# A change to a kernel

A Trainium2 kernel in raw Bass. Each change is traced through the code before it is run; then its result is given, and at the end why.

## The inputs

The reference program's inputs, by name, type and shape:

~~~text
x: float32 [64, 64, 16, 16]
L0_conv_gamma1: float32 [64]
L0_conv_beta1: float32 [64]
L0_conv_w1: float32 [64, 64, 3, 3]
L0_conv_gamma2: float32 [64]
L0_conv_beta2: float32 [64]
L0_conv_w2: float32 [64, 64, 3, 3]
L0_conv_pat: int32 [3, 3]
L0_ffn_router_w: float32 [8, 64]
L0_ffn_w1: float32 [8, 682, 64]
L0_ffn_w2: float32 [8, 64, 682]
L0_ffn_w3: float32 [8, 682, 64]
~~~

## The kernel

This version passes the check below. Parts that the changes do not touch are left out, as marked.

~~~python
from contextlib import ExitStack
import concourse.bass as bass
from concourse import mybir
ALU = mybir.AluOpType
ACT = mybir.ActivationFunctionType
AX = mybir.AxisListType
F32 = mybir.dt.float32
F32R = mybir.dt.float32r
BF16 = mybir.dt.bfloat16
I32 = mybir.dt.int32
ROUND = 1.5 * 2.0 ** 23
LEVELS = 15.0
NOT_CHOSEN = -1e30
def conv_moe_kernel(nc, x, gamma1, beta1, w1, gamma2, beta2, w2, pat, router_w, ew1, ew2, ew3, out):
    N, C, H, W = x.shape
    E, HID, _ = ew1.shape
    HW = H * W
    HALF = N // 2
    S = 512
    IMG = S // HW
    NS = HALF * HW // S
    G = S // 128
    GH = 2 * G
    NP = NS // 2
    GP = 2 * GH
    TOK = N * HW
    TAPS = 9
    ROW = C + 2
    T = 512
    TH = T // 2
    REG = TOK + T
    DUMMY = E * REG
    SNAPS = (4, 6, 8, 10, 12, 14, NS)
    FULL = [(2 * TOK * n // NS - E * (T - 1)) // T // 2 * 2 for n in SNAPS]
    AHEAD = SNAPS[0] + 2
    NF = FULL[-1]
    NH = ((2 * TOK - NF * T) // TH + E - 1 + 1) // 2 * 2
    NT = NF + NH // 2
    NPAD = E * (TH // 128)
    HT = HID // 128
    HR = HID - HT * 128
    KT = HT + 1
    WST = (2 * HT + 1) * 128
    LV = len(SNAPS)
    TAIL3 = 64
    assert NS == 16 and C == 64 and E == 8 and KT == 6 and HR <= 64 and NT % 2 == 0 and NPAD % 4 == 0
# ... lines 47 to 51 left out
    w2sc = nc.dram_tensor("expert_w2", [E * 128, KT * C], F32).ap()
    with ExitStack() as ctx:
        def sb(name, shape, dt=F32):
            return ctx.enter_context(nc.sbuf_tensor(name, shape, dt))
        def sem(name):
            return ctx.enter_context(nc.semaphore(name))
        bank = [ctx.enter_context(nc.psum_tensor(f"bank{i}", [128, 512], F32)) for i in range(8)]
# ... lines 59 to 63 left out
        before = sb("before", [128, 128], BF16)
        ident_bf = sb("ident_bf", [128, 128], BF16)
# ... lines 66 to 75 left out
        xb = sb("x_all", [128, NS * S])
        yb = sb("y_and_rows", [128, NS * GH * ROW])
        rows_all = yb[:, :].rearrange("p (s g r) -> p s g r", s=NS, g=GH)
        cb = sb("conv1_all", [128, NS * S])
        gb = sb("gamma_beta", [128, 4])
        bn = sb("bn_stats", [128, 2, NS, 6])
        mv = sb("bn_mean_var", [128, 2, 2])
        mv2 = sb("bn_moments", [128, 2, 2])
        bt = sb("bn_tmp", [128, 2, 4])
        aff = sb("bn_affine", [128, 2, 2])
        wc = sb("conv_w", [C, 2, C * TAPS])
        wmax = sb("conv_w_max", [C, 2])
# ... lines 88 to 95 stand in the diff
        qpad = [sb(f"quant_padded{u}", [128, IMG, H + 2, W + 2], BF16) for u in range(2)]
        sq = sb("squares", [128, 2, S])
        wide = sb("rstd_wide", [128, GP, C])
        st = sb("stats", [128, 4, GP])
        x1 = [sb(f"x1_{u}", [128, S]) for u in range(2)]
        rows = [sb(f"rows_now{u}", [128, GH * ROW]) for u in range(2)]
        slot_f = sb("slot_f", [128, 2, GP])
        slot_all = sb("slot_all", [128, NS, 2 * GH], I32)
        slot = [sb(f"slot_now{u}", [128, 2 * GH], I32) for u in range(2)]
# ... lines 105 to 109 left out
        lg = sb("logits", [128, NS, GH, E])
        top2 = sb("second_minus_first", [128, NS, GH])
# ... lines 112 to 115 left out
        mm = sb("route_pref", [128, GP])
# ... lines 117 to 120 left out
        bases = sb("base_by_pair", [128, NP, E])
        counts = sb("base_by_level", [128, LV, E])
        gate = sb("gates", [128, 2, NS, GH])
        gsum = sb("gate_sum", [128, NS, GH])
# ... lines 125 to 130 left out
        tmap = sb("tile_map", [1, 4, 128], I32)
        padf = sb("pad_slot_f", [128, TH // 128, E])
        padi = sb("pad_slot", [128, TH // 128, E], I32)
        pads = [sb(f"pad_now{u}", [128, 1], I32) for u in range(2)]
        wr = sb("w13_rows", [128, 2, HT, C])
        wt = sb("w13_tail", [128, C])
        wr2 = sb("w2_rows", [C, HID])
        wsp = sb("w13_split", [128, 2 * HT + 1, 2, C], F32R)
        wstk = sb("w13_stacked", [128, WST], F32R)
        w2s = sb("w2_stacked", [128, KT, C])
        wbuf = [[sb(f"w13_{u}", [128, WST], F32R)[:, :] for u in range(2)]]
        w2buf = [[sb(f"w2_{u}", [128, KT, C])[:, :, :] for u in range(2)]]
        wbuf.append([wsp[:, :, :, :].rearrange("p t d c -> p (t d c)"), wstk[:, :]])
        w2buf.append([yb[:, u * KT * C:(u + 1) * KT * C].rearrange("p (k c) -> p k c", k=KT) for u in range(2)])
        free = [0]
        def carve(*shape):
            n = 1
            for d in shape:
                n *= d
            v = cb[:, free[0]:free[0] + n]
            free[0] += n
            assert free[0] <= NS * S
            if len(shape) == 1:
                return v
            names = "abc"[:len(shape)]
            return v.rearrange(f"p ({' '.join(names)}) -> p {' '.join(names)}",
                               **{names[i]: shape[i] for i in range(1, len(shape))})
# ... lines 158 to 164 stand in the diff
        dest_all = sb("dest_all", [128, NT, 4], I32)
        destc = [sb(f"dest_now{u}", [128, 4], I32) for u in range(2)]
        xT = [[sb(f"xT_{p}_{u}", [128, T], F32R) for u in range(2)] for p in ("hi_lo", "lo_hi")]
        RING = 4
        yk = [[yb[:, (RING * k + v) * GP * C:(RING * k + v + 1) * GP * C] for v in range(RING)] for k in range(2)]
        x_in = [sem(f"x_in{u}") for u in range(2)]
        small_in = sem("small_in")
        gb_in = sem("gamma_beta_in")
        const_p = sem("const_pool")
        const_v = sem("const_vector")
        zero_p = sem("zeroed_pool")
# ... lines 176 to 183 left out
        y_rdy = sem("y_ready")
        x_res = sem("x_plus_y_done")
        staged = sem("rows_staged")
        th_rdy = sem("tanh_ready")
        wm_rdy = sem("wmax_ready")
        wmt_rdy = sem("wmax_turned")
# ... lines 190 to 196 stand in the diff
        agg_rdy = sem("moments_ready")
        pr_rdy = sem("moments_paired")
        bsd_rdy = sem("bn_sd_ready")
# ... lines 200 to 205 stand in the diff
        c1_rdy = sem("conv1_copied")
        x1_rdy = sem("x1_ready")
        x1_kept = sem("x1_kept")
        rT_rdy = sem("rows_turned")
        lg_rdy = sem("logits_ready")
# ... lines 211 to 239 left out
        xt_rdy = sem("xT_ready")
        xt_sb = sem("xT_copied")
# ... lines 242 to 244 left out
        mul_rdy = sem("hidden_ready")
        w2_rdy = sem("w2_done")
        y_sb = sem("y_copied")
        ro_rdy = sem("rows_out_ready")
        yr_sb = sem("y_rows_ready")
# ... lines 250 to 262 left out
        def stripe(t, s):
            return t[:, bass.ds(s * S, S)]
# ... lines 265 to 279 left out
        def pairs(eng, step):
            step(0, first=True)
            with eng.Fori(1, NP - 2) as p:
                step(p)
            step(NP - 2, last=2)
            step(NP - 1, last=1)
        def tiles(eng, tile):
            tile(0, 0, (0, 0, 0), first=True)
# ... lines 288 to 296 left out
            with eng.Fori(NF // 2, NT // 2 - 1) as pair_:
                j = 2 * pair_
                tile(j, 0, (1, 1, 1))
                tile(j + 1, 1, (1, 1, 1))
# ... lines 301 to 307 stand in the diff
            return bank[6 + b % 2]
        cen_ps, bc_ps, var_ps = [bank[0:2], bank[2:4]], bank[4:6], bank[6:8]
        wmt_ps, wma_ps = bank[5][0:2, 0:C], bank[5][0:C, C:C + 2]
        sqs = [sq[:, :, :], cb[:, 0:2 * S].rearrange("p (u n) -> p u n", u=2)]
        rT_ps, lg_ps, pos_ps = bank[2:4], bank[4][:, 0:GP * E], bank[5][:, 0:(GP + 1) * E]
        fin_ps = [bank[0:2], bank[2:4]]
        def gate_of(k, p):
            return gate[:, k, bass.ds(2 * p, 2), :].rearrange("p a g -> p (a g)").unsqueeze(2).broadcast_to([128, GP, C])
        NSMALL = 2 + 1 + 1
        block = ctx.enter_context(nc.Block())
        @block.sync
        def _(sp):
            for p in range(NP):
                if p >= 2:
                    sp.wait_ge(x_in[p % 2], 32 * (p // 2))
                for h in range(2):
                    sp.dma_start(xb[64 * h:64 * h + 64, 2 * S * p:2 * S * (p + 1)]
                                 .rearrange("c (i p) -> c i p", i=2 * IMG), xv[h, p]).then_inc(x_in[p % 2], 16)
# ... lines 326 to 332 stand in the diff
                    sp.dma_start(gb[64 * h:64 * h + 64, k:k + 1],
                                 v.rearrange("(c a) -> c a", a=1)).then_inc(gb_in, 16)
            sp.wait_ge(const_v, 1)
            sp.dma_start(xs[DUMMY:DUMMY + TH, :].rearrange("(p g) c -> p g c", g=2),
                         pad_rows[:]).then_inc(dummy_out, 16)
            sp.wait_ge(w_zero, 1)
            def weights_in(e):
                for k, w in enumerate((ew1, ew3)):
                    we = w.rearrange("e h c -> e (h c)")
                    sp.dma_start(wr[:, k, :, :].rearrange("p t c -> p (t c)"),
                                 we[bass.ds(e, 1), 0:HT * 128 * C].rearrange("a (p n) -> (a p) n", p=128)
                                 ).then_inc(w_in, 16)
                    sp.dma_start(wt[TAIL3 * k:TAIL3 * k + HR, :],
                                 we[bass.ds(e, 1), HT * 128 * C:HID * C].rearrange("a (p n) -> (a p) n", p=HR)
                                 ).then_inc(w_in, 16)
            def weights2_in(e):
                sp.dma_start(wr2[:], ew2[bass.ds(e, 1), :, :].rearrange("a c h -> (a c) h")).then_inc(w2_in, 16)
            def weights_out(e):
                sp.dma_start(wsc[bass.ds(e * 128, 128), :], wstk[:].bitcast(F32)).then_inc(w_out, 16)
                sp.dma_start(w2sc[bass.ds(e * 128, 128), :], w2s[:].rearrange("p k c -> p (k c)")).then_inc(w_out, 16)
            weights_in(0)
            weights2_in(0)
            with sp.Fori(0, E - 1) as e:
                sp.wait_ge(ws_rdy, 2 * e + 2)
                weights_in(e + 1)
                sp.wait_ge(wt_sb, 4 * e + 4)
                weights2_in(e + 1)
                weights_out(e)
            sp.wait_ge(wt_sb, 4 * E)
            weights_out(E - 1)
            sp.wait_ge(dummy_out, 16)
            sp.wait_ge(tmap_rdy, 1)
            sp.wait_ge(w_out, 32 * E)
            def scattered(stripes):
                for u in range(2):
                    sp.wait_ge(scat[u], 16 * 2 * GH * (stripes // 2))
            def load_rows(j, u, two=0):
                sp.wait_ge(split_rdy, j + 1)
                n = T >> two
                for i in range(1 + two):
                    at = tmap[0:1, two, bass.ds(2 * j - 2 * NF + i if two else j, 1)]
                    src = sp.value_load(at, min_val=0, max_val=DUMMY if two else DUMMY - T)
                    sp.dma_start(xrow[u][:, 2 * i:2 * i + n // 128, :],
                                 xs[bass.ds(src, n), :].rearrange("(p g) c -> p g c", g=n // 128)
                                 ).then_inc(xr_in[i][u], 16)
            def load_weights(j, u, two=0, first=False):
                for i in range(1 + two):
                    at = tmap[0:1, 2 + two, bass.ds(2 * j - 2 * NF + i if two else j, 1)]
                    exp = sp.value_load(at, min_val=0, max_val=(E - 1) * 128)
                    if not first and i == 0:
                        sp.wait_ge(h1_rdy, KT * j - KT)
                    sp.dma_start(wbuf[i][u].bitcast(F32), wsc[bass.ds(exp, 128), :]).then_inc(wt_in[i][u], 16)
                    if not first and i == 0:
                        sp.wait_ge(w2_rdy, KT // 2 * j - KT // 2 + 2)
                    sp.dma_start(w2buf[i][u].rearrange("p k c -> p (k c)"), w2sc[bass.ds(exp, 128), :]
                                 ).then_inc(wt_in[i][u], 16)
            scattered(SNAPS[0])
            for u in range(2):
                load_rows(u, u)
                load_weights(u, u, first=True)
            for u in range(2):
                load_rows(2 + u, u)
            for level in range(LV):
                if level:
                    scattered(SNAPS[level])
                with sp.Fori(FULL[level - 1] // 2 - 1 if level else 1, FULL[level] // 2 - 1) as pair_:
# ... lines 399 to 402 left out
            sp.wait_ge(tmap_rdy, 2)
            for u in range(2):
                sp.wait_ge(pad_out[u], 16 * NPAD // 2)
            for u in range(2):
                load_weights(NF - 2 + u, u)
                load_rows(NF + u, u, two=1)
            with sp.Fori(NF // 2, NT // 2 - 1) as pair_:
                j = 2 * pair_
                for u in range(2):
                    load_weights(j + u, u, two=1)
                    load_rows(j + u + 2, u, two=1)
            for u in range(2):
                load_weights(NT - 2 + u, u, two=1)
            for u in range(2):
                sp.wait_ge(y_out[u], 64 * (NT // 2))
            def results(p, v):
                sp.wait_ge(fin_rdy, 2 * p + 2)
                for k in range(2):
                    sp.dma_start(yk[k][v].rearrange("q (i n) -> q i n", i=2),
                                 yout[bass.ds(p * 4 * S + k * TOK, 4 * S), :]
                                 .rearrange("(i q g) c -> q i (g c)", i=2, g=GH)).then_inc(yk_in[v], 16)
            with sp.Fori(0, NP // RING) as turn:
                for v in range(RING):
                    results(RING * turn + v, v)
            sp.wait_ge(o_out, 32 * NP)
        @block.gpsimd
        def _(pool):
            def made(ins, n=[0]):
                n[0] += 1
                ins.then_inc(p_step, 1)
                pool.wait_ge(p_step, n[0])
            made(nc.gpsimd.memset(ident[:], 0.0))
            made(nc.gpsimd.affine_select(out=ident[:], in_=ident[:], compare_op=ALU.not_equal, fill=1.0,
                                         base=0, pattern=[[-1, 128]], channel_multiplier=1))
            made(nc.gpsimd.tensor_copy(ident_bf[:], ident[:]))
            made(nc.gpsimd.memset(before[:], 1.0))
            made(nc.gpsimd.affine_select(out=before[:], in_=before[:], compare_op=ALU.is_gt, fill=0.0,
                                         base=0, pattern=[[1, 128]], channel_multiplier=-1))
            iota = lambda t, pattern, base, cm: made(nc.gpsimd.iota(t, pattern=pattern, base=base,
# ... lines 442 to 446 left out
            iota(pad_off[:], [[128, TH // 128], [0, E]], 0, 1)
            iota(token0[:], [[2 * S, 2], [1, GH]], 0, GH)
            made(nc.gpsimd.memset(ones_bf[:], 1.0))
            pool.sem_inc(const_p, 1)
# ... lines 451 to 457 stand in the diff
                wait_apart(pool, slot_rdy, s + 1)
                if not isinstance(s, int) or s >= 2:
                    wait_apart(pool, scat[u], (s - u) * 128)
                nc.gpsimd.tensor_copy(rows[u][:], rows_all[:, bass.ds(s, 1)].rearrange("p a g r -> p (a g r)"))
# ... lines 462 to 479 left out
            def scatter_y(j, u):
                wait_apart(pool, yr_sb, j + 3)
# ... lines 482 to 499 left out
            late = NS - AHEAD
# ... lines 501 to 525 left out
            with pool.Fori(0, NP // RING) as turn:
# ... lines 527 to 529 left out
        def _(act):
# ... lines 531 to 533 left out
            act.wait_ge(small_in, 16 * NSMALL)
            nc.scalar.activation(wc[:], wc[:], ACT.Tanh).then_inc(th_rdy, 1)
            def square(p):
                v = p % 2
                for u in range(2):
# ... lines 539 to 543 left out
                    nc.scalar.activation(stripe(yb, s), cen_ps[v][u][:], ACT.Copy).then_inc(y_cen, 1)
# ... lines 545 to 547 left out
            def levels(n):
                if n == 0:
                    act.wait_ge(wrec_rdy, 1)
                    for k in range(2):
                        ins = nc.scalar.activation(wc[:, k, :], wc[:, k, :], ACT.Copy, bias=0.5, scale=wrec[:, k:k + 1])
                elif n == 1:
                    act.wait_ge(wq_rdy, 1)
                    ins = nc.scalar.activation(wc[:], wc[:], ACT.Copy, bias=ROUND, scale=LEVELS)
# ... lines 556 to 577 stand in the diff
                                     bias=aff[:, l, 1:2], scale=aff[:, l, 0:1]).then_inc(q_rdy, 1)
            def keep_conv1(s, u):
                act.wait_ge(cv_rdy, s + 3)
                nc.scalar.activation(stripe(cb, s), conv_ps[u][:], ACT.Copy).then_inc(c1_rdy, 1)
            act.wait_ge(bva_rdy, 1)
            nc.scalar.activation(bt[:, 0, 1:2], bt[:, 0, 0:1], ACT.Sqrt).then_inc(bsd_rdy, 1)
            act.wait_ge(aff_rdy, 1)
            pipelined(act, lambda s, u: affine(0, s, u), keep_conv1, NS)
            act.wait_ge(bva_rdy, 2)
            nc.scalar.activation(bt[:, 1, 1:2], bt[:, 1, 0:1], ACT.Sqrt).then_inc(bsd_rdy, 1)
            act.wait_ge(aff_rdy, 2)
            def squares(p):
                for u in range(2):
                    s = 2 * p + u
                    act.wait_ge(x1_rdy, s + 3)
                    nc.scalar.activation(stripe(xb, s), x1[u][:], ACT.Copy).then_inc(x1_kept, 1)
# ... lines 594 to 596 left out
            def route(p, first=False, last=0):
                act.wait_ge(rsd_rdy, 2 * p + 1)
                nc.scalar.activation(st[:, 1, :], st[:, 0, :], ACT.Sqrt).then_inc(rsd_rdy, 1)
                if not last:
                    for u in range(2):
                        affine(1, 2 * p + 4 + u, u)
                if not first:
                    wait_apart(act, w_out, 32 * p)
                for b in range(3):
                    n = min(512, WST - 512 * b)
                    act.wait_ge(wt_ps, 4 * p + b + 1)
                    nc.scalar.activation(wstk[:, 512 * b:512 * b + n], w_bank(b)[:, 0:n],
                                         ACT.Copy).then_inc(wt_sb, 1)
                act.wait_ge(wt_ps, 4 * p + 4)
                nc.scalar.activation(w2s[:, 0:HT, :].rearrange("p k c -> p (k c)"), w_bank(3)[:, 0:HT * C],
                                     ACT.Copy)
                nc.scalar.activation(w2s[0:HR, HT, :], w_bank(3)[0:HR, HT * C:KT * C],
                                     ACT.Copy).then_inc(wt_sb, 1)
                if last != 1:
# ... lines 616 to 620 left out
            act.wait_ge(ex_go, 1)
            nc.scalar.activation(lg[:], lg[:], ACT.Exp).then_inc(ex_rdy, 1)
            nc.scalar.activation(top2[:], top2[:], ACT.Exp).then_inc(ex_rdy, 1)
            nc.scalar.activation(silu_first[:], half_col[:, 0:1], ACT.Silu)
            def silu(j, k):
# ... lines 626 to 638 stand in the diff
                nc.scalar.activation(ysb[u], y_ps[:], ACT.Copy).then_inc(y_sb, 1)
# ... lines 640 to 659 stand in the diff
                act.wait_ge(o_rdy, 2 * p + 6)
                for h in range(2):
                    act.dma_start(outv[h, bass.ds(p, 1)].rearrange("a c i p -> (a c) i p"),
                                  xb[64 * h:64 * h + 64, bass.ds(2 * S * p, 2 * S)]
                                  .rearrange("c (i p) -> c i p", i=2 * IMG)).then_inc(o_out, 16)
            with act.Fori(0, NP) as p:
                store(p)
        @block.vector
        def _(dve):
# ... lines 669 to 688 left out
            for s_ in (qp_rdy, x1_rdy, split_rdy, yr_sb):
                dve.sem_inc(s_, 2)
            dve.sem_inc(mul_rdy, 3)
            for s_ in (rn_rdy, ch_rdy, y_rdy):
# ... lines 693 to 713 left out
            V.tensor_reduce(wmax[:], wc[:], AX.X, ALU.max, apply_absolute_value=True).then_inc(wm_rdy, 1)
# ... lines 715 to 720 left out
            V.tensor_copy(wmax_spread[:], wmax_row[:].broadcast_to([2, C])).then_inc(wmr_rdy, 1)
# ... lines 722 to 733 left out
            def spread(p):
# ... lines 735 to 738 left out
                V.tensor_copy(wide[:], st[:, 2, :].unsqueeze(2).broadcast_to([128, GP, C])).then_inc(rstd_rdy, 1)
                c.end()
            def norm(p, u):
                s = 2 * p + u
                dve.wait_ge(bc_rdy, s + 3)
                dve.wait_ge(y_cen, s + 1)
                V.tensor_tensor(stripe(yb, s), stripe(yb, s), bc_ps[u][:], ALU.mult).then_inc(y_rdy, 1)
            def stats0(p):
# ... lines 747 to 753 stand in the diff
            V.reciprocal(wrec[:], wrec[:]).then_inc(wrec_rdy, 1)
            spread(0)
            for p in range(1, NP):
                variance(p)
                norm(p - 1, 0)
                spread(p)
                norm(p - 1, 1)
                stats0(p - 1)
# ... lines 762 to 777 stand in the diff
            def batch_norm(l, of):
                one(V.bn_aggr(mv[:, l, :], bn[:, l].rearrange("p s n -> p (s n)")))
                V.tensor_copy(mv2[:, l, 0:1], mv[:, l, 0:1])
                V.scalar_tensor_tensor(mv2[:, l, 1:2], mv[:, l, 0:1], mv[:, l, 0:1], mv[:, l, 1:2],
# ... lines 782 to 785 left out
                one(V.tensor_copy(mv[:, l, :], bank[6][:, 0:2]))
# ... lines 787 to 795 left out
                one(V.tensor_scalar(t[:, 2:3], t[:, 2:3], gb[:, 2 * l:2 * l + 1], LEVELS * of, ALU.mult, ALU.mult))
                V.tensor_copy(aff[:, l, 0:1], t[:, 2:3])
                one(V.tensor_tensor(t[:, 3:4], mean, t[:, 2:3], ALU.mult))
                V.scalar_tensor_tensor(aff[:, l, 1:2], gb[:, 2 * l + 1:2 * l + 2], LEVELS, t[:, 3:4],
                                       ALU.mult, ALU.subtract).then_inc(aff_rdy, 1)
            q_chain = chain("vector_quant")
            def quant_round(l, s, u):
                dve.wait_ge(q_rdy, s + l * NS + 1)
                V.tensor_scalar(qt[u][:], qt[u][:], LEVELS, ROUND, ALU.min, ALU.add).then_inc(q_chain.sem, 1)
            def quant_pad(l, s, u):
                dve.wait_ge(q_chain.sem, s + l * NS + 1)
                dve.wait_ge(cv_rdy, s + l * NS + 1)
# ... lines 808 to 814 left out
            def stats1(s, u):
                dve.wait_ge(c1_rdy, s + 3)
                c = b_chain.begin(s, 1)
                c(V.bn_stats(bn[:, 1, bass.ds(s, 1), :].rearrange("p a n -> p (a n)"), stripe(cb, s)))
# ... lines 819 to 821 left out
            pipelined(dve, lambda s, u: quantise(0, s, u),
                      lambda s, u: None if isinstance(s, int) and s == 0 else stats1(s - 1, 1 - u), NS)
            stats1(NS - 1, 1)
            batch_norm(1, 1.0 / (LEVELS * LEVELS))
            r_chain = chain("vector_route")
            def add_conv(p, u):
                s = 2 * p + u
                dve.wait_ge(cv_rdy, s + NS + 3)
                dve.wait_ge(x_res, NS)
                dve.wait_ge(x1_kept, s + 1)
                dve.wait_ge(lg_rdy, p + 1)
                V.scalar_tensor_tensor(x1[u][:], conv_ps[u][:], 1.0 / (LEVELS * LEVELS), stripe(xb, s),
# ... lines 834 to 837 left out
            def route(p, first=False, last=0):
                c = r_chain.begin(p, 21)
                wideof = lambda a, n: a.unsqueeze(2).broadcast_to([128, a.shape[1], n])
# ... lines 841 to 843 left out
                def high():
                    dve.wait_ge(w_in, 64 * p + 64)
                    V.tensor_copy(wsp[:, 0:2 * HT, 0, :], wr_)
                    V.tensor_copy(wsp[:, 2 * HT, 0, :], wt[:]).then_inc(ws_rdy, 1)
                def low(n):
                    def work():
                        dve.wait_ge(ws_rdy, 2 * p + 1)
                        a = slice(4 * n, min(4 * n + 4, 2 * HT))
                        ins = V.tensor_tensor(wsp[:, a, 1, :], wr_[:, a], wsp[:, a, 0, :].bitcast(F32), ALU.subtract)
                        if 4 * n + 4 >= 2 * HT:
                            V.tensor_tensor(wsp[:, 2 * HT, 1, :], wt[:], wsp[:, 2 * HT, 0, :].bitcast(F32), ALU.subtract
                                            ).then_inc(ws_rdy, 1)
                    return work
                def norm_rows(u):
                    def work():
                        rows_s = rows_all[:, bass.ds(2 * p + u, 1)].rearrange("p a g r -> p (a g) r")
                        ins = V.tensor_tensor(rows_s[:, :, 0:C], rT_ps[u][:].rearrange("p (g c) -> p g c", c=C),
# ... lines 861 to 864 left out
                next_conv = [lambda u=u: add_conv(p + 1, u) if last != 1 else None for u in range(2)]
                quant = [lambda f=f, u=u: f(1, 2 * p + 4 + u, u) if not last else None
                         for f in (quant_round, quant_pad) for u in range(2)]
                assert 2 * HT <= 12
# ... lines 869 to 881 left out
                c(V.tensor_reduce(mm[:], rb[:], AX.X, ALU.max), next_conv[1])
                c(V.tensor_tensor(oh[:, 0], rb[:], wideof(mm[:], E), ALU.is_equal),
                  lambda: V.tensor_copy(rows_p[:, :, C + 1], mm[:]))
# ... lines 885 to 889 left out
                c(V.tensor_reduce(mm[:], rb[:], AX.X, ALU.max))
                c(V.tensor_tensor(oh[:, 1], rb[:], wideof(mm[:], E), ALU.is_equal))
# ... lines 892 to 895 left out
                c(V.tensor_tensor(pos[:], pos_ps.rearrange("p (g e) -> p g e", e=E),
                                  base[:].unsqueeze(1).broadcast_to([128, GP + 1, E]), ALU.add))
                c(V.tensor_tensor(rk[:], oh[:], pos[:, 0:GP, :].unsqueeze(1).broadcast_to([128, 2, GP, E]), ALU.mult),
# ... lines 899 to 911 left out
            V.memset(mm[:], 0.0).then_inc(ex_go, 1)
# ... lines 913 to 921 left out
            one(V.tensor_scalar(tmp, cnt, -(T / 2 - 0.5), 1.0 / T, ALU.add, ALU.mult))
# ... lines 923 to 937 left out
            def place(a_, in_t, less_, n_of, start, rows_, reg, exps, col):
# ... lines 939 to 941 left out
                one(V.scalar_tensor_tensor(a_, a_, float(rows_), start, ALU.mult, ALU.add))
# ... lines 943 to 949 left out
            one(V.tensor_scalar(begin, begin, float(T), None, ALU.mult))
            place(flat(a), flat(in_), flat(tmp), flat(tiles_of), flat(begin), T, flat(region[:]),
                  flat(expert_no[:]), 0)
            V.tensor_copy(twide[:, 0, :], tcol[:, 2:3].broadcast_to([128, 128])).then_inc(map_rdy, 1)
            dve.wait_ge(mapT_rdy, 1)
            V.tensor_scalar(expert_of[:, 0, :], bank[5][:, 128:256], -1.0, float(E), ALU.mult, ALU.add)
            V.tensor_copy(tmap[:, 0, :], bank[5][0:1, 0:128])
            V.tensor_scalar(tmap[:, 2, :], bank[5][0:1, 128:256], 128.0, None, ALU.mult).then_inc(tmap_rdy, 1)
            rest, first, nh, ah, inh, less = (th[:, k] for k in range(6))
            one(V.tensor_scalar(first, tmp[:, LV - 1, :], float(NF), 0.0, ALU.add, ALU.max))
            one(V.tensor_tensor(first, first, tiles_of[:, LV - 1, :], ALU.min))
            one(V.scalar_tensor_tensor(first, first, float(T), begin[:, LV - 1, :], ALU.mult, ALU.add))
            one(V.tensor_tensor(rest, cnt[:, LV - 1, :], first, ALU.subtract))
# ... lines 963 to 965 left out
            place(ah, inh, less, nh, first, TH, region[:, 0, :], expert_no[:, 0, :], 1)
            one(V.tensor_scalar(tcol[:, 4:5], tcol[:, 4:5], -float(DUMMY), float(DUMMY), ALU.mult, ALU.add))
            V.tensor_tensor(tcol[:, 1:2], tcol[:, 1:2], tcol[:, 4:5], ALU.add)
            V.tensor_copy(twide[:, 1, :], tcol[:, 3:4].broadcast_to([128, 128])).then_inc(map_rdy, 1)
            dve.wait_ge(mapT_rdy, 2)
            V.tensor_scalar(expert_of[:, 1, :], bank[5][:, 384:512], -1.0, float(E), ALU.mult, ALU.add)
            V.tensor_copy(tmap[:, 1, :], bank[5][0:1, 256:384])
            V.tensor_scalar(tmap[:, 3, :], bank[5][0:1, 384:512], 128.0, None, ALU.mult).then_inc(tmap_rdy, 1)
            d_chain = chain("vector_split")
            def split(j, u, two=0):
                c = d_chain.begin(j, 2)
                dve.wait_ge(xr_in[0][u], (j - u) * 8 + 16)
                if two:
                    dve.wait_ge(xr_in[1][u], (j - NF - u) * 8 + 16)
                if not isinstance(j, int) or j >= 2:
                    dve.wait_ge(xt_rdy, j - 1)
                xr = xrow[u][:, :, 0:C]
                n = 4 >> two
                for i in range(1 + two):
                    at = bass.ds(2 * j - 2 * NF + i if two else j, 1)
                    ins = V.tensor_scalar(second[u][:, n * i:n * i + n], xrow[u][:, n * i:n * i + n, C + 1],
                                          expert_of[:, two, at], float(TOK), ALU.not_equal, ALU.mult)
# ... lines 988 to 993 left out
            def hidden(j, u, k):
                n = KT * j + k
                m = 128 if k < HT else HR
                dve.wait_ge(silu_rdy, n + 1)
                if k < HT:
                    dve.wait_ge(h3_rdy, HT * j + k + 1)
# ... lines 1000 to 1007 stand in the diff
                    dve.wait_ge(y_out[u], (j - u) * 32)
                V.tensor_copy(destc[u][:], dest_all[:, bass.ds(j, 1), :].rearrange("p a g -> p (a g)"))
# ... lines 1010 to 1028 stand in the diff
            dve.wait_ge(ex_rdy, 2)
            one(V.tensor_reduce(gsum[:], lg[:], AX.X, ALU.add))
            one(V.reciprocal(g0, gsum[:]))
            one(V.tensor_tensor(g1, top2[:], g0, ALU.mult))
            one(V.scalar_tensor_tensor(gsum[:], g0, 1e-9, g1, ALU.add, ALU.add))
            one(V.reciprocal(gsum[:], gsum[:]))
            for k in range(2):
                ins = V.tensor_tensor(gate[:, k], gate[:, k], gsum[:], ALU.mult)
# ... lines 1037 to 1042 left out
            def add(p, v):
                for u in range(2):
                    s = 2 * p + u
                    dve.wait_ge(fin_rdy, s + 9)
                    V.tensor_tensor(stripe(xb, s), stripe(xb, s), fin_ps[v % 2][u][:], ALU.add).then_inc(o_rdy, 1)
# ... lines 1048 to 1051 left out
            with dve.Fori(0, NP // RING) as turn:
# ... lines 1053 to 1059 left out
        def _(pe):
            mm = nc.tensor.matmul
            pe.sem_inc(fin_rdy, 8)
            for s_ in (bc_rdy, cv_rdy, w2_rdy, ro_rdy):
# ... lines 1064 to 1068 left out
            def centred(p):
                for u in range(2):
# ... lines 1071 to 1074 left out
                    mm(cen_ps[p % 2][u][:], centre[:], stripe(xb, s), start=True, stop=True).then_inc(cen_rdy, 1)
            def var(p):
                pe.wait_ge(sq_rdy, 2 * p + 2)
                for g in range(2 * G):
                    ins = mm(var_ps[p % 2][:, 2 * g:2 * g + 2],
# ... lines 1080 to 1082 left out
            def spread(p):
                pe.wait_ge(rstd_rdy, p + 1)
                for u in range(2):
                    if p >= 1:
                        pe.wait_ge(y_rdy, 2 * p + u)
                    for g in range(G):
                        ins = nc.tensor.transpose(bc_ps[u][:, 128 * g:128 * g + 128],
                                                  wide[:].rearrange("p g c -> p (g c)")[:, S * u + 128 * g:S * u + 128 * g + 128],
                                                  ident[:])
                    ins.then_inc(bc_rdy, 1)
            centred(0)
            centred(1)
            pe.wait_ge(wm_rdy, 1)
            mm(wmt_ps, wmax[:], ident[0:C, 0:C], start=True, stop=True).then_inc(wmt_rdy, 1)
# ... lines 1097 to 1119 stand in the diff
            def conv(l, s, u):
                pe.wait_ge(qp_rdy, s + l * NS + 3)
                if l == 0:
                    pe.wait_ge(c1_rdy, s + 1)
                else:
                    pe.wait_ge(x1_rdy, s + 1)
                for t in range(TAPS):
                    ky, kx = divmod(t, 3)
                    ins = mm(conv_ps[u][:], wblk[:, l, t, :], qpad[u][:, :, ky:ky + H, kx:kx + W],
                             start=t == 0, stop=t == TAPS - 1)
                ins.then_inc(cv_rdy, 1)
            pair_up(0)
            pipelined(pe, lambda s, u: conv(0, s, u), lambda s, u: None, NS)
            pair_up(1)
            pe.wait_ge(rwt_rdy, 1)
            def turn_rows(p):
                pe.wait_ge(rn_rdy, p + 1)
                for u in range(2):
                    pe.wait_ge(x1_rdy, 2 * p + u + 3)
                    for g in range(G):
                        ins = mm(rT_ps[u][:, 128 * g:128 * g + 128], x1[u][:, 128 * g:128 * g + 128],
                                 centre[:], start=True, stop=True)
                    ins.then_inc(rT_rdy, 1)
                for u in range(2):
                    for g in range(G):
                        ins = mm(lg_ps[:, 16 * (G * u + g):16 * (G * u + g) + 16], x1[u][:, 128 * g:128 * g + 128],
# ... lines 1146 to 1150 left out
            def stack_weights(p):
                pe.wait_ge(ws_rdy, 2 * p + 2)
                for b in range(3):
                    if b == 2:
                        pe.wait_ge(wt_sb, 4 * p + 1)
                    for t in range(4 * b, min(4 * b + 4, 2 * HT + 1)):
# ... lines 1157 to 1161 left out
                w2v = wr2[:, 0:HT * 128].rearrange("c (p t) -> c t p", t=HT)
                for t in range(HT):
                    nc.tensor.transpose(w_bank(3)[:, C * t:C * t + C], w2v[:, t, :], ident[0:C, 0:C])
                nc.tensor.transpose(w_bank(3)[0:HR, C * HT:C * KT], wr2[:, HT * 128:HID],
                                    ident[0:C, 0:C]).then_inc(wt_ps, 1)
            def route(p, first=False, last=0):
                stack_weights(p)
                if last != 1:
                    turn_rows(p + 1)
                pe.wait_ge(ch_rdy, p + 2)
                mm(pos_ps, before[:], chosen[:].rearrange("p g e -> p (g e)"), start=True, stop=False)
                for g in range(GP):
                    n = GP - g
                    ins = mm(pos_ps[:, E * (g + 1):E * (GP + 1)].rearrange("p (g e) -> p g e", e=E), ones_bf[:],
                             chosen[:, g, :].unsqueeze(1).broadcast_to([128, n, E]), start=False, stop=g == GP - 1)
                ins.then_inc(pos_rdy, 1)
                if not last:
# ... lines 1179 to 1183 left out
            for i in range(2):
                pe.wait_ge(map_rdy, i + 1)
                mm(bank[5][0:1, 256 * i:256 * i + 128], tcol[:, i:i + 1], ident[:], start=True, stop=True)
                mm(bank[5][:, 256 * i + 128:256 * i + 256], twide[:, i, :], ident[:], start=True, stop=True
                   ).then_inc(mapT_rdy, 1)
# ... lines 1189 to 1195 stand in the diff
                ins.then_inc(xt_rdy, 1)
            def up(j, u, k, two=0):
                n = KT * j + k
                if k == 0:
                    pe.wait_ge(wt_in[0][u], (j - u) * 16 + 32)
                    if two:
                        pe.wait_ge(wt_in[1][u], (j - NF - u) * 16 + 32)
                    pe.wait_ge(xt_sb, j + 1)
                pe.wait_ge(mul_rdy, n + 1)
                if k < HT:
                    parts = ((h1_ps, k, h1_rdy), (h3_ps, HT + k, h3_rdy))
                else:
                    parts = ((h1_ps, 2 * HT, h1_rdy),)
                for ps, c, rdy in parts:
                    for i in range(1 + two):
                        rows_ = slice(TH * i, TH * i + (T >> two))
                        for p in range(2):
                            ins = mm(ps[k % 3][:, rows_], wbuf[i][u][:, 128 * c:128 * c + 128], xT[p][u][:, rows_],
                                     start=p == 0, stop=p == 1)
                    ins.then_inc(rdy, 1)
            def down(j, u, k, two=0):
                if k == 0:
                    pe.wait_ge(y_sb, j + 1)
                wait_apart(pe, mul_rdy, KT * j + k + 5)
# ... lines 1220 to 1234 stand in the diff
                    ins = nc.tensor.transpose(turn_ps[:, 128 * g:128 * g + 128], ysb[u][:, 128 * g:128 * g + 128],
# ... lines 1236 to 1258 stand in the diff
                pe.wait_ge(g1_rdy, p + 1)
                pe.wait_ge(o_rdy, 2 * p + 2)
                for u in range(2):
                    for g in range(G):
                        ins = nc.tensor.transpose(fin_ps[v % 2][u][:, 128 * g:128 * g + 128],
                                                  yk[0][v][:, S * u + 128 * g:S * u + 128 * g + 128], ident[:])
                    ins.then_inc(fin_rdy, 1)
            with pe.Fori(0, NP // RING) as turn_:
# ... lines 1267 to 1286 left out
~~~

## The check

Each version is built for the chip and then run in the instruction-level simulator with its race detector on. The run must end, and the outputs must be finite and agree with the reference within bounds. A version can fail by a data race, a semaphore race, a deadlock, NaN or inf, wrong values, a read of memory that it has not written, or a refusal by the build. The simulator fills memory that was never written with NaN and refuses most reads of bytes that still belong to an earlier tile.

## Change 1, to the kernel above

~~~diff
--- before.py
+++ after.py
@@ -88,8 +88,8 @@
         wmax_row = sb("conv_w_max_row", [2, 1])
         wmax_spread = sb("conv_w_max_spread", [2, C])
         wrec = sb("conv_w_rec", [C, 2])
-        patf = sb("pat_f", [128, TAPS])
-        pati = sb("pat_i", [128, TAPS], I32)
+        patf = sb("pat_f", [C, TAPS])
+        pati = sb("pat_i", [C, TAPS], I32)
         wdup = sb("conv_w_dup", [C, 2, TAPS, 2, C], BF16)
         wblk = sb("conv_w_blocks", [128, 2, TAPS, 128], BF16)
         qt = [sb(f"quant_tmp{u}", [128, S]) for u in range(2)]
@@ -158,7 +158,7 @@
         xrow = [carve(4, ROW) for u in range(2)]
         hl = [carve(4, 2, C) for u in range(2)]
         sbuf = [carve(T) for u in range(3)]
-        hbuf = [carve(T) for u in range(4)]
+        hbuf = [carve(T) for k in range(HT)] + [wide[:].rearrange("p g c -> p (g c)")[:, 0:T]]
         second = [carve(4) for u in range(2)]
         ysb = [carve(T) for u in range(2)]
         yrow = [carve(4, C) for u in range(2)]
@@ -190,7 +190,7 @@
         wmr_rdy = sem("wmax_row_ready")
         wma_rdy = sem("wmax_all_ready")
         wrec_rdy = sem("wmax_reciprocal_ready")
-        pat_rdy = sem("pat_ready")
+        wmask_rdy = sem("conv_w_masked")
         wq_rdy = sem("conv_w_levels")
         wT_rdy = sem("conv_w_turned")
         wb_rdy = sem("conv_w_blocks_ready")
@@ -200,6 +200,7 @@
         bva_rdy = sem("bn_var_ready")
         aff_rdy = sem("affine_ready")
         y_cen = sem("centred_copied")
+        st_rdy = sem("norm_stats_ready")
         q_rdy = sem("quant_affine_ready")
         qp_rdy = sem("quant_padded_ready")
         cv_rdy = sem("conv_ready")
@@ -301,7 +302,7 @@
             tile(NT - 2, 0, (1, 1, 1), last=2)
             tile(NT - 1, 1, (1, 1, 1), last=1)
         conv_ps = [bank[0], bank[1]]
-        w_bf = bank[6][:, :].bitcast(BF16)
+        w_bf = [bank[6 + k][:, 128:512].bitcast(BF16)[:, 0:TAPS * C] for k in range(2)]
         h1_ps, h3_ps, y_ps = bank[0:3], bank[3:6], bank[6]
         turn_ps = bank[7]
         def w_bank(b):
@@ -326,7 +327,7 @@
                 if p == 1:
                     for k, w in enumerate((w1, w2)):
                         sp.dma_start(wc[:, k, :], w.rearrange("o i a b -> o (i a b)")).then_inc(small_in, 16)
-                    sp.dma_start(pati[:], pat.rearrange("a b -> (a b)").partition_broadcast(128)).then_inc(small_in, 16)
+                    sp.dma_start(pati[:], pat.rearrange("a b -> (a b)").partition_broadcast(C)).then_inc(small_in, 16)
                     sp.dma_start(rw[:], router_w).then_inc(small_in, 16)
             for k, v in enumerate((gamma1, beta1, gamma2, beta2)):
                 for h in range(2):
@@ -451,7 +452,13 @@
             for t in (chosen, rwt, wblk, *qpad):
                 ins = nc.gpsimd.memset(t[:], 0.0)
             ins.then_inc(zero_p, 1)
-            pool.wait_ge(y_rdy, NS + 1)
+            pool.wait_ge(small_in, 16 * NSMALL)
+            made(nc.gpsimd.tensor_copy(patf[:], pati[:]))
+            pool.wait_ge(wq_rdy, 4)
+            wv = wc[:].rearrange("o k (i t) -> o (k i) t", t=TAPS)
+            nc.gpsimd.tensor_tensor(wv, wv, patf[:].unsqueeze(1).broadcast_to([C, 2 * C, TAPS]),
+                                    ALU.mult).then_inc(wmask_rdy, 1)
+            pool.wait_ge(aff_rdy, 1)
             with pool.Fori(0, NS) as s:
                 nc.gpsimd.tensor_tensor(stripe(xb, s), stripe(xb, s), stripe(yb, s), ALU.add).then_inc(x_res, 1)
             def stage(s, u):
@@ -556,22 +563,32 @@
                 elif n == 2:
                     act.wait_ge(wq_rdy, 2)
                     ins = nc.scalar.activation(wc[:], wc[:], ACT.Copy, bias=-ROUND)
+                elif n == 3:
+                    act.wait_ge(wq_rdy, 3)
+                    ins = nc.scalar.activation(wc[:], wc[:], ACT.Copy, bias=-LEVELS, scale=2.0)
                 else:
-                    act.wait_ge(wq_rdy, 3)
-                    for k in range(2):
-                        for d in range(2):
-                            ins = nc.scalar.activation(wdup[:, k, :, d, :],
-                                                       wc[:, k, :].rearrange("o (i t) -> o t i", t=TAPS),
-                                                       ACT.Copy, bias=-LEVELS, scale=2.0)
+                    k = n - 4
+                    act.wait_ge(wmask_rdy, 1)
+                    for d in range(2):
+                        ins = nc.scalar.activation(wdup[:, k, :, d, :],
+                                                   wc[:, k, :].rearrange("o (i t) -> o t i", t=TAPS), ACT.Copy)
                 ins.then_inc(wq_rdy, 1)
+            def blocks(k):
+                act.wait_ge(wT_rdy, k + 1)
+                turned = w_bf[k].rearrange("p (t c) -> p t c", t=TAPS)
+                nc.scalar.activation(wblk[0:64, k, :, 0:64], turned[0:64], ACT.Copy)
+                nc.scalar.activation(wblk[64:128, k, :, 64:128], turned[64:128], ACT.Copy).then_inc(wb_rdy, 1)
             square(0)
             square(1)
             for p in range(NP):
                 sd(p)
                 if p + 2 < NP:
                     square(p + 2)
-                if p < 4:
+                if p < 6:
                     levels(p)
+            act.wait_ge(zero_p, 1)
+            blocks(0)
+            blocks(1)
             def affine(l, s, u):
                 act.wait_ge(qp_rdy, s + l * NS + 1)
                 nc.scalar.activation(qt[u][:], stripe(cb if l else yb, s), ACT.Relu,
@@ -626,13 +643,11 @@
                 m = 128 if k < HT else HR
                 act.wait_ge(h1_rdy, KT * j + k + 1)
                 nc.scalar.activation(sbuf[k % 3][0:m, :], h1_ps[k % 3][0:m, :], ACT.Silu).then_inc(silu_rdy, 1)
-            def copy_xT(j, u, part):
-                if part == 0:
-                    act.wait_ge(xt_rdy, j + 1)
-                    nc.scalar.activation(xT[0][u][:], turn_ps[:], ACT.Copy)
-                    nc.scalar.activation(xT[1][u][0:C, :], turn_ps[C:2 * C, :], ACT.Copy)
-                else:
-                    nc.scalar.activation(xT[1][u][C:2 * C, :], turn_ps[0:C, :], ACT.Copy).then_inc(xt_sb, 1)
+            def copy_xT(j, u):
+                act.wait_ge(xt_rdy, j + 1)
+                nc.scalar.activation(xT[0][u][:], turn_ps[:], ACT.Copy)
+                nc.scalar.activation(xT[1][u][0:C, :], turn_ps[C:2 * C, :], ACT.Copy)
+                nc.scalar.activation(xT[1][u][C:2 * C, :], turn_ps[0:C, :], ACT.Copy).then_inc(xt_sb, 1)
             def copy_y(j, u):
                 act.wait_ge(w2_rdy, KT // 2 * j + KT // 2 + 2)
                 act.wait_ge(ro_rdy, j + 1)
@@ -640,20 +655,11 @@
             def tile(j, u, two, first=False, last=0):
                 if not first:
                     copy_y(j - 1, 1 - u)
-                if last != 1:
-                    copy_xT(j + 1, 1 - u, 0)
-                silu(j, 2)
-                if last != 1:
-                    copy_xT(j + 1, 1 - u, 1)
-                for k in range(3, KT):
+                for k in range(KT):
                     silu(j, k)
                 if last != 1:
-                    silu(j + 1, 0)
-                    silu(j + 1, 1)
-            copy_xT(0, 0, 0)
-            copy_xT(0, 0, 1)
-            silu(0, 0)
-            silu(0, 1)
+                    copy_xT(j + 1, 1 - u)
+            copy_xT(0, 0)
             tiles(act, tile)
             copy_y(NT - 1, 1)
             def store(p):
@@ -747,7 +753,7 @@
                 for u in range(2):
                     s = 2 * p + u
                     dve.wait_ge(y_rdy, s + 2)
-                    V.bn_stats(bn[:, 0, s, :], stripe(yb, s))
+                    V.bn_stats(bn[:, 0, s, :], stripe(yb, s)).then_inc(st_rdy, 1)
             variance(0)
             dve.wait_ge(wma_rdy, 1)
             one(V.tensor_scalar(wrec[:], wma_ps, 2.0, None, ALU.mult))
@@ -762,16 +768,9 @@
             norm(NP - 1, 0)
             norm(NP - 1, 1)
             stats0(NP - 1)
-            V.tensor_copy(patf[:], pati[:]).then_inc(pat_rdy, 1)
+            dve.wait_ge(st_rdy, NS)
+            V.memset(hbuf[HT], 0.0)
             dve.wait_ge(zero_p, 1)
-            for k in range(2):
-                dve.wait_ge(wT_rdy, k + 1)
-                turned = w_bf[:, 0:TAPS * C].rearrange("p (t c) -> p t c", t=TAPS)
-                masked = lambda h: V.tensor_tensor(wblk[h:h + C, k, :, h:h + C], turned[h:h + C],
-                                                   patf[h:h + C].unsqueeze(2).broadcast_to([C, TAPS, C]), ALU.mult)
-                dve.wait_ge(pat_rdy, 1)
-                masked(0)
-                masked(C).then_inc(wb_rdy, 1)
             dve.wait_ge(rT2, 1)
             V.tensor_copy(rwt[0:64, 0:E], bank[7][0:64, 0:E])
             V.tensor_copy(rwt[64:128, E:2 * E], bank[7][64:128, 0:E]).then_inc(rwt_rdy, 1)
@@ -1000,8 +999,8 @@
                     h3 = h3_ps[k % 3][:]
                 else:
                     h3 = h1_ps[k % 3][TAIL3:TAIL3 + HR, :]
-                dve.wait_ge(w2_rdy, KT // 2 * j + k // 2 + 1)
-                V.tensor_tensor(hbuf[(2 * u + k) % 4][0:m, :], sbuf[k % 3][0:m, :], h3, ALU.mult).then_inc(mul_rdy, 1)
+                dve.wait_ge(w2_rdy, KT // 2 * j + k // 2)
+                V.tensor_tensor(hbuf[k][0:m, :], sbuf[k % 3][0:m, :], h3, ALU.mult).then_inc(mul_rdy, 1)
             def rows_out(j, u):
                 dve.wait_ge(ro_rdy, j + 3)
                 if not isinstance(j, int) or j >= 2:
@@ -1010,19 +1009,14 @@
                 V.tensor_reduce(yrow[u], turn_ps[:].rearrange("p (g h c) -> p g c h", g=4, h=2), AX.X, ALU.add
                                 ).then_inc(yr_sb, 1)
             def tile(j, u, two, first=False, last=0):
+                for k in range(KT):
+                    hidden(j, u, k)
+                    if k == 1 and not first:
+                        rows_out(j - 1, 1 - u)
                 if not last:
                     split(j + 2, u, two[2])
-                for k in range(2, KT):
-                    hidden(j, u, k)
-                    if k == 4 and not first:
-                        rows_out(j - 1, 1 - u)
-                if last != 1:
-                    hidden(j + 1, 1 - u, 0)
-                    hidden(j + 1, 1 - u, 1)
             split(0, 0)
             split(1, 1)
-            hidden(0, 0, 0)
-            hidden(0, 0, 1)
             tiles(dve, tile)
             rows_out(NT - 1, 1)
             g0, g1 = gate[:, 0], gate[:, 1]
@@ -1097,23 +1091,23 @@
             var(0)
             pe.wait_ge(wmr_rdy, 1)
             mm(wma_ps, wmax_spread[:], ident[0:2, 0:2], start=True, stop=True).then_inc(wma_rdy, 1)
+            def turn_conv_weights(k):
+                pe.wait_ge(wq_rdy, k + 5)
+                for t in range(TAPS):
+                    ins = nc.tensor.transpose(w_bf[k][:, C * t:C * t + C],
+                                              wdup[:, k, t, :, :].rearrange("o d i -> o (d i)"), ident_bf[0:C, 0:C])
+                ins.then_inc(wT_rdy, 1)
             for p in range(NP):
                 if p + 2 < NP:
                     centred(p + 2)
                 if p + 1 < NP:
                     var(p + 1)
                 spread(p)
-            pe.wait_ge(wq_rdy, 4)
-            for k in range(2):
-                if k:
-                    pe.wait_ge(wb_rdy, k)
-                for t in range(TAPS):
-                    ins = nc.tensor.transpose(w_bf[:, C * t:C * t + C],
-                                              wdup[:, k, t, :, :].rearrange("o d i -> o (d i)"), ident_bf[0:C, 0:C])
-                ins.then_inc(wT_rdy, 1)
+                if p >= NP - 2:
+                    turn_conv_weights(p - NP + 2)
+            pe.wait_ge(wb_rdy, 2)
             pe.wait_ge(rr_rdy, 1)
             nc.tensor.transpose(bank[7][:, 0:E], rwc[:].rearrange("e d c -> e (d c)"), ident[0:E, 0:E]).then_inc(rT2, 1)
-            pe.wait_ge(wb_rdy, 2)
             def pair_up(l):
                 pe.wait_ge(agg_rdy, l + 1)
                 mm(bank[6][:, 0:2], pair[:], mv2[:, l, :], start=True, stop=True).then_inc(pr_rdy, 1)
@@ -1189,7 +1183,7 @@
             def turn(j, u, first=False):
                 pe.wait_ge(split_rdy, j + 3)
                 if not first:
-                    pe.wait_ge(yr_sb, j)
+                    pe.wait_ge(yr_sb, j + 1)
                 for g in range(4):
                     ins = nc.tensor.transpose(turn_ps[:, 128 * g:128 * g + 128],
                                               hl[u][:, g, :, :].rearrange("p d c -> p (d c)"), ident[:])
@@ -1220,15 +1214,14 @@
                 for e in range(1 + two):
                     rows_ = slice(TH * e, TH * e + (T >> two))
                     for i in range(k, k + 2):
-                        m = 128 if i < HT else HR
                         h = 64 * (i % 2)
-                        ins = mm(y_ps[h:h + 64, rows_], w2buf[e][u][0:m, i, :], hbuf[(2 * u + i) % 4][0:m, rows_],
+                        ins = mm(y_ps[h:h + 64, rows_], w2buf[e][u][:, i, :], hbuf[i][:, rows_],
                                  start=i < 2 and e == 0, stop=i >= KT - 2 and e == two)
                 ins.then_inc(w2_rdy, 1)
             def rows_out(j, u, last=False):
                 pe.wait_ge(y_sb, j + 2)
                 if not last:
-                    pe.wait_ge(xt_sb, j + 3)
+                    pe.wait_ge(xt_sb, j + 2)
                 else:
                     pe.wait_ge(yr_sb, j + 2)
                 for g in range(4):
@@ -1236,23 +1229,15 @@
                                               ident[:])
                 ins.then_inc(ro_rdy, 1)
             def tile(j, u, two, first=False, last=0):
+                for k in range(KT):
+                    up(j, u, k, two[0])
+                    if k == 2 and not first:
+                        rows_out(j - 1, 1 - u)
                 if last != 1:
                     turn(j + 1, 1 - u, first)
-                up(j, u, 2, two[0])
-                up(j, u, 3, two[0])
-                down(j, u, 0, two[0])
-                up(j, u, 4, two[0])
-                if not first:
-                    rows_out(j - 1, 1 - u, last == 1)
-                up(j, u, 5, two[0])
-                down(j, u, 2, two[0])
-                if last != 1:
-                    up(j + 1, 1 - u, 0, two[1])
-                    up(j + 1, 1 - u, 1, two[1])
-                down(j, u, 4, two[0])
+                for k in range(0, KT, 2):
+                    down(j, u, k, two[0])
             turn(0, 0, True)
-            up(0, 0, 0)
-            up(0, 0, 1)
             tiles(pe, tile)
             rows_out(NT - 1, 1, True)
             def turn_back(p, v):
~~~

### Trace

1. The hunks, in order.
- `patf`/`pati` shrink to [64, 9]; the DMA broadcasts to C partitions.
- `hbuf` becomes `HT` = 5 carves of `cb` plus columns 0:512 of `wide`.
- `pat_rdy` becomes `wmask_rdy`; `st_rdy` is new.
- `w_bf[k]` is fp32 columns 128:416 of bank 6+k.
- GpSimd copies `patf` and masks `wc`; its residual loop waits on `aff_rdy` 1 instead of `y_rdy`.
- ScalarE: `levels` 3 to 5, `blocks` into `wblk`; `copy_xT` is merged and `tile` is reordered.
- VectorE: `st_rdy`, a memset of `hbuf[HT]`, the masking removed; `hidden` uses `hbuf[k]` and a lower `w2_rdy` wait; `tile` is reordered.
- TensorE: weight turns move into the `p` loop; `wb_rdy` 2 moves up; `yr_sb` and `xt_sb` waits change; `down` reads 128 rows; `tile` is reordered.

2. Weight chain. `levels` 0 to 3 raise `wq_rdy` to 4, and GpSimd masks in place after that. `patf` is ordered by `small_in` and `made`. `levels(4)` and `levels(5)` wait on `wmask_rdy` 1 and give 5 and 6, matching `wq_rdy, k + 5`. The values are mask·(2q−15), as before. The GpSimd operands are all in SBUF. `zero_p` is raised before these waits, so `act.wait_ge(zero_p, 1)` cannot cycle.

3. Do the turns collide with `var_ps` in banks 6 and 7? The last write to bank 6 is `var(6)`. The turn at p = 6 follows `spread(6)`, which waits on `rstd_rdy` 7; VectorE raises that after its `variance(6)`. Bank 7 is turned after `spread(7)`, with `rstd_rdy` 8. The body of `variance` is left out; the printed wait follows it. `wb_rdy` 2 precedes both the `rT2` transpose and `pair_up(0)`, so the reads by `blocks` are finished.

4. Residual loop. `aff_rdy` 1 follows all norms, so `yb` is final. GpSimd writes `xb` and reads `yb`; `affine(0)` only reads `yb`. No conflict.

5. Is the memset of `wide` ordered after its earlier uses? TensorE's `spread(7)` increments `bc_rdy` to 17 and 18; `norm(7, u)` waits on `s + 3` = 17 and 18. VectorE's own copy into `wide` precedes `rstd_rdy` 8, which precedes those. The wait `st_rdy` 16 covers the last `bn_stats`. No printed line touches `wide` in `route`; part of `route` is left out.

6. `down` at i = 5 reads rows HR:128 of `hbuf[5]`, zero from the memset, and rows HR:128 of `w2buf[e][u][:, 5, :]`. Those come from `w2s` via `w2sc`. Of block `HT`, `route` writes only `w2s[0:HR, HT, :]`. The passing code already sends all of `w2s` out, after `sp.wait_ge(w_zero, 1)`. The lines that raise `w_zero` are left out, so what these rows hold is not shown; NaN there would survive the multiply by zero.

7. Space in `cb`: 2·264 + 2·512 + 3·512 + 5·512 + 8 + 2·512 + 2·256 = 7192 of 8192 columns. The assert holds.

8. Initial counts, from the unchanged waits: `yr_sb` 2, `split_rdy` 2, `mul_rdy` 3. `ro_rdy` and `w2_rdy` start at 2 (`rows_out` waits `j + 3`, `copy_y` waits `3j + 5`). `xt_sb` starts at 0 (`up` waits `j + 1`). `y_sb` starts at 1 (`down` waits `j + 1` at j = 0). Then `copy_y(j)` gives `y_sb` = j + 2 and `copy_xT(j)` gives `xt_sb` = j + 1.

9. `hbuf` reuse. `hidden(j, k)` waits on `w2_rdy` 3j + k//2. The pair m = k//2 of tile j−1 raises it to 2 + 3(j−1) + m + 1 = 3j + m, which is exact. For j = 0 the waits are 0, 1, 2, all met initially. `down` waits on `mul_rdy` 6j + k + 5, which is `hidden(j, k+1)`.

10. Bank 7 (`turn_ps`). TensorE order: `turn(0)`, `up(0, ·)`, `turn(1)`, `down(0)`, `up(1, 0..2)`, `rows_out(0)`, `up(1, 3..5)`, `turn(2)`.
- `turn(1)` has `first` set. `copy_xT(0)` is covered by `xt_sb` 1 in `up(0, 0)`.
- `rows_out(j)` waits on `xt_sb` j + 2, which is `copy_xT(j+1)`, the last reader.
- `turn(J)` waits on `yr_sb` J + 1. VectorE's `rows_out(J−2)` gives 2 + (J−1) = J + 1, again exact.
- `rows_out(NT−2)` waits on `xt_sb` NT, which is reached. The final call waits on `yr_sb` NT + 1, which is `rows_out(NT−2)`.

11. Is there a cycle? VectorE's `rows_out(j−1)`, after `hidden(j, 1)`, needs TensorE's, issued after `up(j, 2)`. That `up` waits on `mul_rdy` 6j + 3, which is `hidden(j−1, 5)`, already issued. `up(j, 3)` needs `hidden(j, 0)`, and `up(j, 5)` needs `hidden(j, 2)`, which follows the released `rows_out`. `copy_y(j−1)` needs `down(j−1)`, whose inputs are earlier. `copy_xT(j+1)` needs `turn(j+1)`, which needs `split(j+1)` from the end of VectorE tile j−1. `split(j+2)` waits on `xt_rdy` j + 1, and `turn(j)` is long done. No cycle.

12. Do the unchanged weight-load waits still fit the new order? `load_weights(j)` overwrites `wbuf[·][u]`, last read by `up(j−2)`. It waits on `h1_rdy` 6j − 6, the last matmul of `up(j−2, 5)`; the Trainium skill, "TensorE: Matmul & The Clock Gate", states that matmuls end in program order. `w2_rdy` 3j − 1 is the last `down` of tile j−2. Both hold. `ysb[u]` is rewritten after `ro_rdy` j + 1, the turn of tile j−2, and `y_ps` after `y_sb` j + 1.

13. Buffers `sbuf` and `xT`. `silu(j, k)` overwrites `sbuf[k % 3]` after `h1_rdy`, whose `up` waited on `hidden(n−3)`. `copy_xT(j+1)` overwrites `xT[·][1−u]`, read by `up(j−1)`, which precedes `turn(j+1)` on TensorE. VectorE reads `h1_ps[2]` at k = 5 only after `silu_rdy`.

14. Bank 6 accumulation. `start` on i = 0 and 1 touches different quadrants, and those flags are unchanged. Bank 6 and bank 7 aliases `w_bank` only in the earlier phase.

15. Two `xrow` checks. `split(j+2)` reads `xrow[u]` under `xr_in`, and writes `hl[u]`, freed by `turn(j)`. It writes `dest_all` slot j + 2, while `rows_out` reads slot j − 1.

16. Weighing. Every changed semaphore count matches its producer and no cycle appears. The riskiest new ordering is the bf16 turn into banks 6 and 7, closed by `pe.wait_ge(rstd_rdy, p + 1)` and `pe.wait_ge(wb_rdy, 2)`. The open point is the wider read of `w2buf` rows HR:128, whose deciding lines are left out. The printed lines show no fault, so a pass is expected.

Verdict before the run: it passes the check (chance of passing: 66 in 100).

### Result

The version passed the check. It also gave the right result on a Trainium2 chip.

## Why change 1 passed

A near version failed with a data race:

~~~text
RaceCondition: Single-core race (core 0)
READ(bn_stats) without proper synchronization with prior op WRITE(bn_stats) which is DVE instruction #114, but this READ is only synchronized with DVE instructions through #113.
Prior Instruction I-3463 : DVE BNStats wait:S[y_ready]>=16 out=[dt.float32@bn_stats_set+84:[[192, 128], [1, 6]]] in=[dt.float32@y_and_rows_set+7168:[[8448, 128], [1, 512]]] 
Current Instruction I-3472 : DVE BNStatsAggregate wait:S[gamma_beta_in]>=128 out=[dt.float32@bn_mean_var_set:[[4, 128], [1, 2]]] in=[dt.float32@bn_stats_set:[[192, 128], [1, 96]]]  update:S[vector_straight]++1
~~~

From that version to this one:

~~~diff
--- before.py
+++ after.py
@@ -201,4 +201,5 @@
         aff_rdy = sem("affine_ready")
         y_cen = sem("centred_copied")
+        st_rdy = sem("norm_stats_ready")
         q_rdy = sem("quant_affine_ready")
         qp_rdy = sem("quant_padded_ready")
@@ -753,5 +754,5 @@
                     s = 2 * p + u
                     dve.wait_ge(y_rdy, s + 2)
-                    V.bn_stats(bn[:, 0, s, :], stripe(yb, s))
+                    V.bn_stats(bn[:, 0, s, :], stripe(yb, s)).then_inc(st_rdy, 1)
             variance(0)
             dve.wait_ge(wma_rdy, 1)
@@ -768,4 +769,5 @@
             norm(NP - 1, 1)
             stats0(NP - 1)
+            dve.wait_ge(st_rdy, NS)
             V.memset(hbuf[HT], 0.0)
             dve.wait_ge(zero_p, 1)
~~~

The tightest place is the hand-over from `stats0` to `batch_norm(0, …)` on VectorE. `V.bn_stats(bn[:, 0, s, :], …)` writes `bn` for 16 stripes, and `V.bn_aggr` then reads all 96 values of `bn[:, 0]`. The rule comes from the Trainium skill, "VectorE: DVE Perf Modes": program order does not make a read after a write safe between consecutive VectorE instructions. The message asks for more: a semaphore covering the write, although instructions stand in between.

In the kernel before the change, `V.tensor_copy(patf[:], pati[:]).then_inc(pat_rdy, 1)` followed `stats0(NP - 1)`, and `dve.wait_ge(pat_rdy, 1)` stood before `batch_norm`; that pair likely gave the order. The change removes it and supplies `.then_inc(st_rdy, 1)` on each `bn_stats` with `dve.wait_ge(st_rdy, NS)`: 16 increments, wait for 16.

The near version lacks these lines. I-3463 writes `bn_stats` at offset 84, stripe 14 at 6 values each, and waits on `y_ready` 16 = s + 2. It is DVE instruction #114; the aggregate I-3472 is synchronized only through #113.

The skill page measured that one intervening VectorE instruction also removes the stale read, and the memset and two `rwt` copies intervene, so the message is stricter than that measurement, which did not cover `bn_stats`; no chip run of the near version is shown. The passing version was right on the chip.

The trace in hindsight. The trace still missed the real risk: it never listed `dve.wait_ge(pat_rdy, 1)` among the waits removed with the masking block, nor the `bn_aggr` read of `bn`. Step 5 names the deciding line, "`st_rdy` 16 covers the last `bn_stats`", but under the memset of `wide`, which it does not guard; step 16 ranked the turns into banks 6 and 7 as riskiest. Steps 3, 5 and 6 rested on left-out lines, step 8 on inferred starting counts. The finite, correct outputs settle step 6: rows HR:128 of `w2buf` hold no NaN. The clean run also settles steps 3 and 5 for the race detector.

To carry over. When a block is moved off an engine, list each wait removed with it and ask which earlier writes of that same engine it also ordered; here the `bn_stats` writes needed a covering wait or an explicit drain before `bn_aggr`.
